# A change to a kernel

A Trainium2 kernel in Tile for eight cores. Each change is traced through the code before it is run; then its result is given, and at the end why.

## The inputs

From the reference program:

~~~python
kernel_name = 'mk_xattn_ffn_d2_seqx_r2_778531'
~~~

The reference program's inputs, by name, type and shape, before any split over the cores:

~~~text
x: bfloat16 [8, 512, 512]
ctx_768: bfloat16 [8, 512, 384]
L0_xattn_Wv: bfloat16 [256, 512]
L0_xattn_bv: bfloat16 [256]
L0_xattn_Wt: bfloat16 [256, 384]
L0_xattn_bt: bfloat16 [256]
L0_ffn_w1: bfloat16 [2048, 512]
L0_ffn_conv_w: bfloat16 [2048, 1, 3]
L0_ffn_conv_b: bfloat16 [2048]
L0_ffn_w2: bfloat16 [512, 2048]
L1_xattn_w_q: bfloat16 [512, 512]
L1_xattn_b_q: bfloat16 [512]
L1_xattn_w_k: bfloat16 [384, 512]
L1_xattn_b_k: bfloat16 [512]
L1_xattn_w_v: bfloat16 [384, 512]
L1_xattn_b_v: bfloat16 [512]
L1_xattn_w_o: bfloat16 [512, 512]
L1_xattn_b_o: bfloat16 [512]
L1_ffn_W_r: bfloat16 [512, 512]
L1_ffn_W_k: bfloat16 [512, 512]
L1_ffn_W_v: bfloat16 [512, 512]
L1_ffn_mu_r: bfloat16 [512]
L1_ffn_mu_k: bfloat16 [512]
~~~

## The kernel

This version passes the check below. Lines that stand in the diff are not repeated here, as marked.

~~~python
# ... lines 1 to 4 stand in the diff
U16 = mybir.dt.uint16
FP16 = mybir.dt.float16
ALU = mybir.AluOpType
ACT = mybir.ActivationFunctionType
AX = mybir.AxisListType
P = 128
GROUPS = [list(range(8))]
MAGIC = 12582912.0
EIGHT = ("core_a", "core_b", "hbm")
def input_shard_spec():
    return {
        "x": (EIGHT, None, None),
        "ctx_768": (EIGHT, None, None),
        "L0_ffn_w1": (EIGHT, None),
        "L0_ffn_w2": (None, EIGHT),
        "L1_ffn_W_r": (EIGHT, None),
        "L1_ffn_W_k": (EIGHT, None),
        "L1_ffn_W_v": (EIGHT, None),
    }
def kernel(tc, ins, outs):
    nc = tc.nc
    V, S, G, T = nc.vector, nc.scalar, nc.gpsimd, nc.tensor
    out = outs[0]
    with (
# ... lines 29 to 34 stand in the diff
        def w(name, shape, dt=BF16, bufs=2):
            return wp.tile(shape, dt, name=name, tag=name, bufs=bufs)
        def ca(name, shape, tag, dt=BF16):
            return cp.tile(shape, dt, name=name, tag=tag)
# ... lines 39 to 79 stand in the diff
                      ("L1_xattn_b_v", 4), ("L1_ffn_mu_r", 4), ("L1_ffn_mu_k", 4)):
# ... lines 81 to 88 stand in the diff
        nc.sync.dma_start(out=wq[:], in_=ins["L1_xattn_w_q"][:, :].rearrange("(a p) d -> p a d", p=P))
        wo = c("wo", [P, 4, 512])
        nc.sync.dma_start(out=wo[:], in_=ins["L1_xattn_w_o"][:, :].rearrange("(a p) d -> p a d", p=P))
        bo = c("bo", [P, 512])
        nc.sync.dma_start(out=bo[:], in_=ins["L1_xattn_b_o"][:].unsqueeze(0).to_broadcast([P, 512]))
        ident = c("ident", [P, P])
        make_identity(nc, ident[:])
        onesf = c("onesf", [P, P], F32)
        V.memset(onesf[:], 1.0)
        ones = c("ones", [P, P])
        V.memset(ones[:], 1.0)
        nhalf = c("nhalf", [P, 4], F32)
        G.memset(nhalf[:], -0.5)
        x3T = c("x3T", [P, 4, 514])
        G.memset(x3T[:, :, 0:2], 0.0)
        hsb = [c(f"hs{k}", [P, 2, 514]) for k in range(2)]
        for k in range(2):
            G.memset(hsb[k][:, :, 0:1], 0.0)
# ... lines 107 to 254 stand in the diff
        V.tensor_copy(vcol[:], ps[:])
        ps = one([P, 3, 16], BF16)
        for j in range(3):
            T.transpose(ps[:, j, :], cw[:].rearrange("a (p j) -> a p j", j=3)[:, :, j], ident[0:16, 0:16])
        cwc = c("cwc", [P, 16, 3])
# ... lines 260 to 299 stand in the diff
            ps = one([P, 512])
            for kt in range(3):
                T.matmul(ps[:], lhsT=wk[:, kt, m * P:(m + 1) * P], rhs=ctxT[:, kt, :], start=kt == 0, stop=kt == 2)
            S.activation(kT[:, m, :], ps[:], ACT.Identity, bias=col("L1_xattn_b_k", m))
        for i in range(4):
            ps = one([P, 512])
            for kt in range(3):
                T.matmul(ps[:], lhsT=ctxT[:, kt, i * P:(i + 1) * P], rhs=wvx[:, kt, :], start=kt == 0, stop=kt == 2)
            S.copy(out=vat[:, i, :], in_=ps[:])
        bvb = c("bvb", [P, 4, P])
        for g in range(4):
            G.tensor_copy(bvb[:, g, :], col("L1_xattn_b_v", g).to_broadcast([P, P]))
        ps = one([P, 512])
        for g in range(4):
            T.matmul(ps[:], lhsT=bvb[:, g, :], rhs=wo[:, g, :], start=g == 0, stop=g == 3)
# ... lines 315 to 335 stand in the diff
        hscb = w("hscb", [P, 4])
        with nc.allow_low_precision("scale row is applied in bf16 and inverted from the same value"):
            V.reciprocal(out=hscb[:], in_=hm[:])
        ps = one([P, 512])
        for i in range(4):
            dg = w("dg", [P, P], BF16, 4)
            V.tensor_scalar(out=dg[:], in0=ident[:], scalar1=hscb[:, i:i + 1], scalar2=None, op0=ALU.mult)
            T.matmul(ps[:, i * P:(i + 1) * P], lhsT=ones[:], rhs=dg[:], start=True, stop=True)
        hrow = c("hrow", [P, 512])
        S.copy(out=hrow[:], in_=ps[:])
        hinv = w("hinv", [P, 4], F32)
        V.reciprocal(out=hinv[:], in_=hscb[:])
        V.tensor_scalar(out=hinv[:], in0=hinv[:], scalar1=mean[:, 1:2], scalar2=None, op0=ALU.mult)
        hq = hsil
        for m in range(16):
            h16 = w("h16", [P, 512], FP16)
            V.tensor_tensor(out=h16[:], in0=hsil[:, m, :], in1=hrow[:], op=ALU.mult)
            V.tensor_scalar(out=hq[:, m, :], in0=h16[:], scalar1=MAGIC, scalar2=MAGIC, op0=ALU.add, op1=ALU.subtract)
        x2b = ca("x2b", [P, 4, 512], "pro", F32)
        x2T = ca("x2T", [P, 4, 512], "xT")
        qT = ca("qT", [P, 4, 512], "xqT")
        oT = ca("oT", [P, 4, 512], "x_sb")
        sc = 1.0 / float(32.0 ** 0.5)
        def down(ch):
            pd = big([P, 2, 512])
            for m in range(16):
                for ii in range(2):
                    i = ch * 2 + ii
                    T.matmul(pd[:, ii, :], lhsT=hq[:, m, i * P:(i + 1) * P], rhs=w2T[:, m // 2, (m % 2) * 512:(m % 2 + 1) * 512], start=m == 0, stop=m == 15)
            for ii in range(2):
                i = ch * 2 + ii
# ... lines 367 to 374 stand in the diff
                for a in range(2):
                    for kt in range(4):
# ... lines 377 to 456 stand in the diff
~~~

## The check

Each version is built for the chip and then run in the instruction-level simulator with its race detector on. The run must end, and the outputs must be finite and agree with the reference within bounds. A version can fail by a data race, a semaphore race, a deadlock, NaN or inf, wrong values, a read of memory that it has not written, or a refusal by the build. The simulator fills memory that was never written with NaN and refuses most reads of bytes that still belong to an earlier tile. Tile gives a tile its slot at its first write; tiles of one tag take their slots in the order in which the code first writes them, while other ready work may be reordered; a deadlock over slots is found when the kernel is built. The race detector takes semaphore waits and drains, with what follows from them, as order. Queue order serves between TensorE's matmuls and transposes, except in the row-tile case below; on another engine it does not order a compute instruction's write after an earlier compute instruction's read, whatever the distance. It also counts as data races, when nothing orders them, two engines on one PSUM bank and 32-partition quadrant, reads included; two matmuls from different row tiles of one tiling mode into one bank and quadrant; and two Pool instructions in which different Q7 cores both read or both write the same 16 partitions, the cores being counted from each operand's start partition. A wait on an engine's compute instruction covers its earlier compute instructions. Most reads of SBUF or PSUM bytes last written under another tensor's name are refused, padding included.

## Change 1, to the kernel above

~~~diff
--- before.py
+++ after.py
@@ -1,4 +1,5 @@
-from concourse import mybir, bass
+from contextlib import ExitStack
+from concourse import mybir
 from concourse.masks import make_identity
 F32 = mybir.dt.float32
 BF16 = mybir.dt.bfloat16
@@ -29,6 +30,7 @@
         tc.sbuf_pool(name="const", bufs=1) as cp,
         tc.sbuf_pool(name="work", bufs=2) as wp,
         tc.psum_pool(name="ps", bufs=1) as pp,
+        ExitStack() as stack,
     ):
         def c(name, shape, dt=BF16):
             return cp.tile(shape, dt, name=name, tag=name)
@@ -39,41 +41,40 @@
         def f512(name="f512"):
             return wp.tile([P, 512], F32, name=name, tag="f512", bufs=4)
         def big(shape, dt=F32):
-            return pp.tile(shape, dt, name="big", tag="big", bufs=3)
+            return pp.tile(shape, dt, name="big", tag="big", bufs=2)
         def one(shape, dt=F32):
-            return pp.tile(shape, dt, name="one", tag="one", bufs=2)
-        def gather(dst, src):
-            with tc.collective(replica_groups=GROUPS, shared_outs=[dst], sems=1) as cc:
-                (rs,) = cc.sems
-                inc = cc.remote_dma_broadcast_einops(dst, src, remote_sem=rs, repeat="R p f -> S p R f")
-                cc.wait_inc(rs, inc, acquire=[dst])
-        pro = ca("pro", [P, 4, 1024], "pro")
-        w1s = pro[:, 0].rearrange("p (a d) -> p a d", a=2)
-        nc.sync.dma_start(out=w1s, in_=ins["L0_ffn_w1"][:, :].rearrange("(a p) d -> p a d", p=P))
-        w2s = pro[:, 1].rearrange("p (a d) -> p a d", a=4)
-        nc.scalar.dma_start(out=w2s, in_=ins["L0_ffn_w2"][:, :].rearrange("(a p) h -> p a h", p=P))
+            return pp.tile(shape, dt, name="one", tag="one", bufs=4)
+        def send(cc, k, dst, src):
+            return cc.remote_dma_broadcast_einops(dst, src, remote_sem=cc.sems[k], repeat="R p f -> S p R f")
         x_sb = ca("x_sb", [P, 4, 512], "x_sb")
         xr_ = ins["x"][0].rearrange("(i p) d -> p i d", p=P)
         nc.sync.dma_start(out=x_sb[:, 0:2, :], in_=xr_[:, 0:2, :])
-        nc.sync.dma_start(out=x_sb[:, 2:4, :], in_=xr_[:, 2:4, :])
         ctx = c("ctx", [P, 4, 384])
         nc.scalar.dma_start(out=ctx[:], in_=ins["ctx_768"][0].rearrange("(i p) d -> p i d", p=P))
+        nc.sync.dma_start(out=x_sb[:, 2:4, :], in_=xr_[:, 2:4, :])
+        Wt = c("Wt", [P, 2, 384])
+        nc.scalar.dma_start(out=Wt[:], in_=ins["L0_xattn_Wt"][:, :].rearrange("(a p) d -> p a d", p=P))
         Wv = c("Wv", [P, 2, 512])
         nc.sync.dma_start(out=Wv[:], in_=ins["L0_xattn_Wv"][:, :].rearrange("(a p) d -> p a d", p=P))
-        Wt = c("Wt", [P, 2, 384])
-        nc.scalar.dma_start(out=Wt[:], in_=ins["L0_xattn_Wt"][:, :].rearrange("(a p) d -> p a d", p=P))
-        vo = {}
+        pro = ca("pro", [P, 4, 1024], "pro")
+        w1s = pro[:, 0].rearrange("p (a d) -> p a d", a=2)
+        nc.scalar.dma_start(out=w1s, in_=ins["L0_ffn_w1"][:, :].rearrange("(a p) d -> p a d", p=P))
+        w2s = pro[:, 1].rearrange("p (a d) -> p a d", a=4)
+        nc.sync.dma_start(out=w2s, in_=ins["L0_ffn_w2"][:, :].rearrange("(a p) h -> p a h", p=P))
         vecs0 = c("vecs0", [4, P])
-        nc.sync.dma_start(out=vecs0[0:2, :], in_=ins["L0_xattn_bv"][:].rearrange("(a p) -> a p", p=P))
-        nc.sync.dma_start(out=vecs0[2:4, :], in_=ins["L0_xattn_bt"][:].rearrange("(a p) -> a p", p=P))
+        nc.gpsimd.dma_start(out=vecs0[0:2, :], in_=ins["L0_xattn_bv"][:].rearrange("(a p) -> a p", p=P))
+        nc.gpsimd.dma_start(out=vecs0[2:4, :], in_=ins["L0_xattn_bt"][:].rearrange("(a p) -> a p", p=P))
         wrk = c("wrk", [P, 512])
         nc.scalar.dma_start(out=wrk[0:64, :], in_=ins["L1_ffn_W_r"][:, :])
-        nc.scalar.dma_start(out=wrk[64:128, :], in_=ins["L1_ffn_W_k"][:, :])
+        nc.sync.dma_start(out=wrk[64:128, :], in_=ins["L1_ffn_W_k"][:, :])
         wvv = c("wvv", [64, 512])
-        nc.scalar.dma_start(out=wvv[:], in_=ins["L1_ffn_W_v"][:, :])
+        nc.sync.dma_start(out=wvv[:], in_=ins["L1_ffn_W_v"][:, :])
         cw = c("cw", [16, 384])
         nc.sync.dma_start(out=cw[:], in_=ins["L0_ffn_conv_w"][:, :, :].rearrange("(a p) o j -> a (p o j)", p=P))
+        wk = c("wk", [P, 3, 512])
+        nc.sync.dma_start(out=wk[:], in_=ins["L1_xattn_w_k"][:, :].rearrange("(a p) d -> p a d", p=P))
         NV = 36
+        vo = {}
         vecs = c("vecs", [NV, P])
         r0 = 0
         for nm, n in (("L0_ffn_conv_b", 16), ("L1_xattn_b_k", 4), ("L1_xattn_b_q", 4),
@@ -81,8 +82,6 @@
             nc.sync.dma_start(out=vecs[r0:r0 + n, :], in_=ins[nm][:].rearrange("(a p) -> a p", p=P))
             vo[nm] = r0
             r0 += n
-        wk = c("wk", [P, 3, 512])
-        nc.sync.dma_start(out=wk[:], in_=ins["L1_xattn_w_k"][:, :].rearrange("(a p) d -> p a d", p=P))
         wvx = c("wvx", [P, 3, 512])
         nc.sync.dma_start(out=wvx[:], in_=ins["L1_xattn_w_v"][:, :].rearrange("(a p) d -> p a d", p=P))
         wq = c("wq", [P, 4, 512])
@@ -107,148 +106,174 @@
             G.memset(hsb[k][:, :, 513:514], 0.0)
         def col(nm, i):
             return vcol[:, vo[nm] + i:vo[nm] + i + 1]
-        w12T = cp.tile([P, 16, 1024], BF16, name="w12T", tag="w12T")
-        w1T = w12T[:, 0:8, :]
-        w2T = w12T[:, 8:16, :]
-        wffT = c("wffT", [P, 8, 768])
-        mean = c("mean", [P, 2], F32)
-        th = c("th", [P, 2], F32)
-        nth = c("nth", [P, 2], F32)
-        w1raw = pro[:, 2]
-        w2raw = pro[:, 3]
-        with tc.high_priority():
-            pabs = c("pabs", [P, 2], F32)
-            junk = w("ta", [P, 1024], BF16, 3)
-            V.tensor_reduce(out=pabs[:, 0:1], in_=pro[:, 0], axis=AX.X, op=ALU.add, apply_absolute_value=True)
-            S.activation(junk[:], pro[:, 1], ACT.Abs, accum_out=pabs[:, 1:2])
-            ps = one([P, 2])
-            T.matmul(ps[0:16, :], lhsT=onesf[:, 0:16], rhs=pabs[:], start=True, stop=True)
-            tot = c("tot", [16, 2], F32)
-            V.tensor_copy(tot[:], ps[0:16, :])
-            totg = c("totg", [16, 8, 2], F32)
-            gather(totg[:], tot[:])
-            tsum = c("tsum", [1, 2], F32)
-            V.tensor_reduce(out=tsum[:], in_=totg[0:1].rearrange("p r f -> p f r"), axis=AX.X, op=ALU.add)
-            ps = one([P, 2])
-            T.matmul(ps[:], lhsT=onesf[0:1, :], rhs=tsum[:], start=True, stop=True)
-            V.tensor_scalar(out=th[:], in0=ps[:], scalar1=0.5 / (2048 * 512), scalar2=0.5e-5, op0=ALU.mult, op1=ALU.max)
-            V.tensor_scalar(out=nth[:], in0=th[:], scalar1=-1.0, scalar2=None, op0=ALU.mult)
-            V.tensor_scalar(out=mean[:], in0=th[:], scalar1=2.0, scalar2=None, op0=ALU.mult)
-            ps = big([P, 4, 256], BF16)
-            for kt in range(4):
-                for a in range(2):
-                    T.transpose(ps[:, kt, a * P:(a + 1) * P], w1s[:, a, kt * P:(kt + 1) * P], ident[:])
-            S.copy(out=w1raw.rearrange("p (a d) -> p a d", a=4), in_=ps[:])
-            ps = big([P, 2, 512], BF16)
-            for hh in range(2):
-                for a in range(4):
-                    T.transpose(ps[:, hh, a * P:(a + 1) * P], w2s[:, a, hh * P:(hh + 1) * P], ident[:])
-            S.copy(out=w2raw.rearrange("p (a d) -> p a d", a=2), in_=ps[:])
-            for k, raw in ((0, w1raw), (1, w2raw)):
-                flat = raw
-                ta = w("ta", [P, 1024], BF16, 3)
-                tb = w("ta", [P, 1024], BF16, 3)
-                V.tensor_scalar(out=ta[:], in0=flat, scalar1=th[:, k:k + 1], scalar2=None, op0=ALU.is_gt)
-                V.tensor_scalar(out=tb[:], in0=flat, scalar1=nth[:, k:k + 1], scalar2=None, op0=ALU.is_lt)
-                V.tensor_tensor(out=ta[:], in0=ta[:], in1=tb[:], op=ALU.subtract)
-                gather((w1T, w2T)[k], ta[:])
-        def ln_stats(s, nm):
-            st = w("bnst", [P, 6], F32, 4)
-            V.bn_stats(out=st[:], in_=s)
-            mv = w("mv", [P, 2], F32, 6)
-            V.bn_aggr(out=mv[:], in_=st[:])
-            rstd = w("rstd", [P, 2], F32, 6)
-            G.tensor_scalar(out=rstd[:, 1:2], in0=mv[:, 1:2], scalar1=1e-5, scalar2=None, op0=ALU.add)
-            G.tensor_tensor(out=rstd[:, 0:1], in0=rstd[:, 1:2], in1=nhalf[:, 0:1], op=ALU.pow)
-            return mv[:, 0:1], rstd[:, 0:1]
         def ev(eng, dst, src):
             if eng is S:
                 S.copy(out=dst, in_=src)
             else:
                 V.tensor_copy(dst, src)
-        def transpose_tile(dst, src, nk, eng):
-            ps = one([P, nk, P], BF16)
-            for kt in range(nk):
-                T.transpose(ps[:, kt, :], src[:, kt * P:(kt + 1) * P], ident[:])
-            ev(eng, dst, ps[:])
-        def norm_transposed(dst, src, eng):
-            m, r = ln_stats(src, "n")
-            xn = w("xn", [P, 512], BF16, 3)
-            V.tensor_scalar(out=xn[:], in0=src, scalar1=m, scalar2=r, op0=ALU.subtract, op1=ALU.mult)
-            transpose_tile(dst, xn, 4, eng)
+        def normed(srcs):
+            n = len(srcs)
+            mv = w("mv", [P, 2, 2], F32, 6)
+            for k, s in enumerate(srcs):
+                st = w("bnst", [P, 6], F32, 4)
+                V.bn_stats(out=st[:], in_=s)
+                V.bn_aggr(out=mv[:, k, :], in_=st[:])
+            rstd = w("rstd", [P, 2, 2], F32, 6)
+            G.tensor_scalar(out=rstd[:, 1, 0:n], in0=mv[:, 0:n, 1], scalar1=1e-5, scalar2=None, op0=ALU.add)
+            G.tensor_tensor(out=rstd[:, 0, 0:n], in0=rstd[:, 1, 0:n], in1=nhalf[:, 0:n], op=ALU.pow)
+            xns = []
+            for k, s in enumerate(srcs):
+                xn = w("xn", [P, 512], BF16, 4)
+                V.tensor_scalar(out=xn[:], in0=s, scalar1=mv[:, k, 0:1], scalar2=rstd[:, 0, k:k + 1], op0=ALU.subtract, op1=ALU.mult)
+                xns.append(xn)
+            return xns
+        def flip(dst, srcs, nk, eng):
+            n = len(srcs)
+            ps = one([P, nk, n, P], BF16)
+            for i, s in enumerate(srcs):
+                for kt in range(nk):
+                    T.transpose(ps[:, kt, i, :], s[:, kt * P:(kt + 1) * P], ident[:])
+            ev(eng, dst, ps[:].rearrange("p k n f -> p k (n f)"))
         vps = one([P, 4], BF16)
+        ctxT = c("ctxT", [P, 3, 512])
+        xT = ca("xT", [P, 4, 512], "xT")
+        WtT = c("WtT", [P, 3, 256])
+        WvT = c("WvT", [P, 4, 256])
+        xn01 = normed([x_sb[:, i, :] for i in (0, 1)])
+        flip(ctxT[:, :, 0:256], [ctx[:, i, :] for i in (0, 1)], 3, S)
+        flip(ctxT[:, :, 256:512], [ctx[:, i, :] for i in (2, 3)], 3, S)
+        flip(xT[:, :, 0:256], xn01, 4, S)
+        xn23 = normed([x_sb[:, i, :] for i in (2, 3)])
+        flip(WtT[:], [Wt[:, a, :] for a in range(2)], 3, V)
         T.transpose(vps[:], vecs0[:], ident[0:4, 0:4])
         bvt = c("bvt", [P, 4], F32)
         V.tensor_copy(bvt[:], vps[:])
-        xT = ca("xT", [P, 4, 512], "xT")
-        for i in range(4):
-            norm_transposed(xT[:, :, i * P:(i + 1) * P], x_sb[:, i, :], S)
-        WvT = c("WvT", [P, 4, 256])
-        for a in range(2):
-            transpose_tile(WvT[:, :, a * P:(a + 1) * P], Wv[:, a, :], 4, V)
-        ctxT = c("ctxT", [P, 3, 512])
-        for i in range(4):
-            transpose_tile(ctxT[:, :, i * P:(i + 1) * P], ctx[:, i, :], 3, S)
-        WtT = c("WtT", [P, 3, 256])
-        for a in range(2):
-            transpose_tile(WtT[:, :, a * P:(a + 1) * P], Wt[:, a, :], 3, V)
-        tT = c("tT", [P, 2, 512])
-        tT2 = w("ta", [P, 2, 512], BF16, 3)
-        vT = c("vT", [P, 2, 512])
-        vT2 = w("ta", [P, 2, 512], BF16, 3)
-        for b0, dst, wT, src, nk in ((2, tT, WtT, ctxT, 3), (0, vT, WvT, xT, 4)):
+        flip(xT[:, :, 256:512], xn23, 4, S)
+        flip(WvT[:], [Wv[:, a, :] for a in range(2)], 4, V)
+        pabs = c("pabs", [P, 2], F32)
+        junk = w("ta", [P, 1024], BF16, 3)
+        S.activation(junk[:], pro[:, 0], ACT.Abs, accum_out=pabs[:, 0:1])
+        junk = w("ta", [P, 1024], BF16, 3)
+        S.activation(junk[:], pro[:, 1], ACT.Abs, accum_out=pabs[:, 1:2])
+        ps = one([P, 2])
+        T.matmul(ps[0:16, :], lhsT=onesf[:, 0:16], rhs=pabs[:], start=True, stop=True)
+        tot = c("tot", [16, 2], F32)
+        V.tensor_copy(tot[:], ps[0:16, :])
+        totg = c("totg", [16, 8, 2], F32)
+        with tc.collective(replica_groups=GROUPS, shared_outs=[totg[:]], sems=1) as cc:
+            inc = send(cc, 0, totg[:], tot[:])
+            cc.wait_inc(cc.sems[0], inc, acquire=[totg[:]])
+        def project(dst, b0, wT, src, nk):
             ps = big([P, 2, 512])
             for m in range(2):
                 for kt in range(nk):
                     T.matmul(ps[:, m, :], lhsT=wT[:, kt, m * P:(m + 1) * P], rhs=src[:, kt, :], start=kt == 0, stop=kt == nk - 1)
-                if b0 == 0:
+                if m == 0:
                     S.activation(dst[:, m, :], ps[:, m, :], ACT.Identity, bias=bvt[:, b0 + m:b0 + m + 1])
                 else:
                     V.tensor_scalar(out=dst[:, m, :], in0=ps[:, m, :], scalar1=bvt[:, b0 + m:b0 + m + 1], scalar2=None, op0=ALU.add)
-        G.tensor_tensor(out=tT2[:], in0=tT[:], in1=tT[:], op=ALU.mult)
-        V.tensor_tensor(out=vT2[:], in0=vT[:], in1=vT[:], op=ALU.mult)
-        ps = one([P, 512])
-        for m in range(2):
-            T.matmul(ps[:], lhsT=ones[:], rhs=tT2[:, m, :], start=m == 0, stop=m == 1)
-        lnt = f512()
-        V.tensor_scalar(out=lnt[:], in0=ps[:], scalar1=1e-18, scalar2=None, op0=ALU.max)
-        S.activation(lnt[:], lnt[:], ACT.Ln)
-        rt = c("rt", [P, 512], F32)
-        S.activation(rt[:], lnt[:], ACT.Exp, scale=-0.5)
-        ps = one([P, 4])
+        def inv_norm(nm, y):
+            y2 = w("ta", [P, 2, 512], BF16, 3)
+            V.tensor_tensor(out=y2[:], in0=y[:], in1=y[:], op=ALU.mult)
+            ps = one([P, 4])
+            for i in range(4):
+                for m in range(2):
+                    T.matmul(ps[:, i:i + 1], lhsT=y2[:, m, i * P:(i + 1) * P], rhs=ones[:, 0:1], start=m == 0, stop=m == 1)
+            ss = c(nm + "s", [P, 4], F32)
+            V.tensor_scalar(out=ss[:], in0=ps[:], scalar1=1e-30, scalar2=None, op0=ALU.max)
+            r = c(nm + "r", [P, 4], F32)
+            G.tensor_tensor(out=r[:], in0=ss[:], in1=nhalf[:], op=ALU.pow)
+            return ss, r
+        tT = c("tT", [P, 2, 512])
+        vT = c("vT", [P, 2, 512])
+        project(tT, 2, WtT, ctxT, 3)
+        ts_, rt = inv_norm("t", tT)
+        project(vT, 0, WvT, xT, 4)
+        vs_, rv = inv_norm("v", vT)
+        rtp = one([P, 512])
         for i in range(4):
-            for m in range(2):
-                T.matmul(ps[:, i:i + 1], lhsT=vT2[:, m, i * P:(i + 1) * P], rhs=ones[:, 0:1], start=m == 0, stop=m == 1)
-        lnv = c("lnv", [P, 4], F32)
-        V.tensor_scalar(out=lnv[:], in0=ps[:], scalar1=1e-30, scalar2=None, op0=ALU.max)
-        rv = c("rv", [P, 4], F32)
-        G.tensor_tensor(out=rv[:], in0=lnv[:], in1=nhalf[:], op=ALU.pow)
+            dg = w("dgf", [P, P], F32, 2)
+            V.tensor_scalar(out=dg[:], in0=ident[:], scalar1=rt[:, i:i + 1], scalar2=None, op0=ALU.mult)
+            T.matmul(rtp[:, i * P:(i + 1) * P], lhsT=onesf[:], rhs=dg[:], start=True, stop=True)
+        si = c("si", [P, 4], F32)
+        V.scalar_tensor_tensor(out=si[:], in0=vs_[:], scalar=1e8, in1=rv[:], op0=ALU.mult, op1=ALU.mult)
+        w1raw = pro[:, 2]
+        w2raw = pro[:, 3]
+        ps = one([P, 4, 2, P], BF16)
+        for kt in range(4):
+            for a in range(2):
+                T.transpose(ps[:, kt, a, :], w1s[:, a, kt * P:(kt + 1) * P], ident[:])
+        S.copy(out=w1raw, in_=ps[:].rearrange("p k a f -> p (k a f)"))
+        ps = one([P, 2, 4, P], BF16)
+        for hh in range(2):
+            for a in range(4):
+                T.transpose(ps[:, hh, a, :], w2s[:, a, hh * P:(hh + 1) * P], ident[:])
+        S.copy(out=w2raw, in_=ps[:].rearrange("p k a f -> p (k a f)"))
+        tsum = c("tsum", [1, 2], F32)
+        V.tensor_reduce(out=tsum[:], in_=totg[0:1].rearrange("p r f -> p f r"), axis=AX.X, op=ALU.add)
+        ps = one([P, 2])
+        T.matmul(ps[:], lhsT=onesf[0:1, :], rhs=tsum[:], start=True, stop=True)
+        th = c("th", [P, 2], F32)
+        V.tensor_scalar(out=th[:], in0=ps[:], scalar1=0.5 / (2048 * 512), scalar2=0.5e-5, op0=ALU.mult, op1=ALU.max)
+        nth = c("nth", [P, 2], F32)
+        V.tensor_scalar(out=nth[:], in0=th[:], scalar1=-1.0, scalar2=None, op0=ALU.mult)
+        mean = c("mean", [P, 2], F32)
+        V.tensor_scalar(out=mean[:], in0=th[:], scalar1=2.0, scalar2=None, op0=ALU.mult)
+        w12T = cp.tile([P, 16, 1024], BF16, name="w12T", tag="w12T")
+        w1T = w12T[:, 0:8, :]
+        w2T = w12T[:, 8:16, :]
+        wffT = c("wffT", [P, 8, 768])
+        def ternary(k, flat):
+            ta = w("ta", [P, 1024], BF16, 3)
+            tb = w("ta", [P, 1024], BF16, 3)
+            V.tensor_scalar(out=ta[:], in0=flat, scalar1=th[:, k:k + 1], scalar2=None, op0=ALU.is_gt)
+            V.tensor_scalar(out=tb[:], in0=flat, scalar1=nth[:, k:k + 1], scalar2=None, op0=ALU.is_lt)
+            t = c(f"tern{k}", [P, 1024])
+            V.tensor_tensor(out=t[:], in0=ta[:], in1=tb[:], op=ALU.subtract)
+            return t[:]
+        wcc = stack.enter_context(tc.collective(replica_groups=GROUPS, shared_outs=[w1T, w2T, wffT[:]], sems=3))
+        inc1 = send(wcc, 0, w1T, ternary(0, w1raw))
         x1 = c("x1", [P, 4, 512], F32)
         xqT = ca("xqT", [P, 4, 512], "xqT")
-        for i in range(4):
-            if i % 2 == 0:
-                psd = big([P, 2, 512])
-            for m in range(2):
-                T.matmul(psd[:, i % 2, :], lhsT=vT[:, m, i * P:(i + 1) * P], rhs=tT[:, m, :], start=m == 0, stop=m == 1)
-            rr = f512()
-            G.tensor_scalar(out=rr[:], in0=rt[:], scalar1=rv[:, i:i + 1], scalar2=1e8, op0=ALU.mult, op1=ALU.min)
-            V.tensor_tensor(out=rr[:], in0=psd[:, i % 2, :], in1=rr[:], op=ALU.mult)
-            V.tensor_tensor(out=x1[:, i, :], in0=rr[:], in1=x_sb[:, i, :], op=ALU.add)
-            m_, r_ = ln_stats(x1[:, i, :], "q")
-            nm_ = w("nm", [P, 1], F32, 4)
-            V.tensor_scalar(out=nm_[:], in0=m_, scalar1=-1.0, scalar2=None, op0=ALU.mult)
-            d = f512()
-            S.activation(d[:], x1[:, i, :], ACT.Identity, bias=nm_[:])
-            am = w("am", [P, 4], F32, 4)
-            V.tensor_reduce(out=am[:, 0:1], in_=d[:], axis=AX.X, op=ALU.max, apply_absolute_value=True)
-            V.tensor_scalar(out=am[:, 1:2], in0=am[:, 0:1], scalar1=r_, scalar2=1e-5, op0=ALU.mult, op1=ALU.max)
-            V.tensor_scalar(out=am[:, 1:2], in0=am[:, 1:2], scalar1=1.0 / 127.0, scalar2=None, op0=ALU.mult)
-            V.reciprocal(out=am[:, 2:3], in_=am[:, 1:2])
-            V.tensor_scalar(out=am[:, 3:4], in0=am[:, 2:3], scalar1=r_, scalar2=None, op0=ALU.mult)
-            V.tensor_scalar(out=d[:], in0=d[:], scalar1=am[:, 3:4], scalar2=MAGIC, op0=ALU.mult, op1=ALU.add)
-            xq = w("xn", [P, 512], BF16, 3)
-            V.tensor_scalar(out=xq[:], in0=d[:], scalar1=MAGIC, scalar2=am[:, 1:2], op0=ALU.subtract, op1=ALU.mult)
-            transpose_tile(xqT[:, :, i * P:(i + 1) * P], xq, 4, S)
+        sm = c("sm", [P, 4, 8], F32)
+        psds = []
+        for pr in range(2):
+            psd = big([P, 2, 512])
+            for a in range(2):
+                i = pr * 2 + a
+                for m in range(2):
+                    T.matmul(psd[:, a, :], lhsT=vT[:, m, i * P:(i + 1) * P], rhs=tT[:, m, :], start=m == 0, stop=m == 1)
+                psds.append(psd[:, a, :])
+        for pr in range(2):
+            tl = (pr * 2, pr * 2 + 1)
+            ds = {}
+            for i in tl:
+                A = f512()
+                V.scalar_tensor_tensor(out=A[:], in0=rtp[:], scalar=si[:, i:i + 1], in1=psds[i], op0=ALU.min, op1=ALU.mult)
+                V.scalar_tensor_tensor(out=x1[:, i, :], in0=A[:], scalar=rv[:, i:i + 1], in1=x_sb[:, i, :], op0=ALU.mult, op1=ALU.add, accum_out=sm[:, i, 0:1])
+                V.tensor_scalar(out=sm[:, i, 1:2], in0=sm[:, i, 0:1], scalar1=-1.0 / 512, scalar2=None, op0=ALU.mult)
+                d = ds[i] = f512()
+                S.activation(d[:], x1[:, i, :], ACT.Identity, bias=sm[:, i, 1:2])
+                jk = w("jk", [P, 512])
+                S.activation(jk[:], d[:], ACT.Square, accum_out=sm[:, i, 2:3])
+                G.tensor_scalar(out=sm[:, i, 3:4], in0=sm[:, i, 2:3], scalar1=1.0 / 512, scalar2=1e-5, op0=ALU.mult, op1=ALU.add)
+                G.tensor_tensor(out=sm[:, i, 3:4], in0=sm[:, i, 3:4], in1=nhalf[:, 0:1], op=ALU.pow)
+                V.tensor_reduce(out=sm[:, i, 4:5], in_=d[:], axis=AX.X, op=ALU.max, apply_absolute_value=True)
+            lo, hi = tl[0], tl[1] + 1
+            r_ = sm[:, lo:hi, 3]
+            V.tensor_tensor(out=sm[:, lo:hi, 5], in0=sm[:, lo:hi, 4], in1=r_, op=ALU.mult)
+            V.tensor_scalar(out=sm[:, lo:hi, 5], in0=sm[:, lo:hi, 5], scalar1=1e-5, scalar2=1.0 / 127.0, op0=ALU.max, op1=ALU.mult)
+            V.reciprocal(out=sm[:, lo:hi, 6], in_=sm[:, lo:hi, 5])
+            V.tensor_tensor(out=sm[:, lo:hi, 7], in0=sm[:, lo:hi, 6], in1=r_, op=ALU.mult)
+            xqs = []
+            for i in tl:
+                d = ds[i]
+                V.tensor_scalar(out=d[:], in0=d[:], scalar1=sm[:, i, 7:8], scalar2=MAGIC, op0=ALU.mult, op1=ALU.add)
+                xq = w("xn", [P, 512], BF16, 4)
+                V.tensor_scalar(out=xq[:], in0=d[:], scalar1=MAGIC, scalar2=sm[:, i, 5:6], op0=ALU.subtract, op1=ALU.mult)
+                xqs.append(xq)
+            flip(xqT[:, :, lo * P:hi * P], xqs, 4, S)
+        inc2 = send(wcc, 1, w2T, ternary(1, w2raw))
         ps = one([P, NV], BF16)
         T.transpose(ps[:], vecs[:], ident[0:NV, 0:NV])
         vcol = c("vcol", [P, NV], F32)
@@ -260,40 +285,54 @@
         V.tensor_copy(cwc[:], ps[:].rearrange("p j m -> p m j"))
         cws = c("cws", [P, 16, 3], F32)
         V.tensor_scalar(out=cws[:], in0=cwc[:], scalar1=mean[:, 0:1], scalar2=None, op0=ALU.mult)
-        diag = c("diag", [P, 8, 3, P])
-        for mp in range(0, 8, 2):
+        PEC = (0, 2, 4, 6, 7)
+        diag = c("diag", [P, 2 * len(PEC), 3, P])
+        for k, mp in enumerate(PEC):
             m = mp * 2
-            G.tensor_tensor(out=diag[:, mp:mp + 2], in0=ident[:].unsqueeze(1).unsqueeze(1).to_broadcast([P, 2, 3, P]),
+            G.tensor_tensor(out=diag[:, 2 * k:2 * k + 2], in0=ident[:].unsqueeze(1).unsqueeze(1).to_broadcast([P, 2, 3, P]),
                             in1=cwc[:, m:m + 2, :].unsqueeze(3).to_broadcast([P, 2, 3, P]), op=ALU.mult)
+        wcc.wait_inc(wcc.sems[0], inc1, acquire=[w1T])
         hsil = ca("hsil", [P, 16, 512], "hsil")
         hmax = c("hmax", [P, 2, 512])
+        def silu_max(mp, a, src, **kw):
+            m = mp * 2 + a
+            S.activation(hsil[:, m, :], src, ACT.Silu, **kw)
+            if mp < 7 and a == 0:
+                return
+            lo = m if mp == 7 else m - 1
+            n = m + 1 - lo
+            hcur = hsil[:, lo:m + 1, :]
+            ab = hmax if mp == 0 else w("ta", [P, 2, 512], BF16, 3)
+            V.tensor_scalar(out=ab[:, 0:n].bitcast(U16), in0=hcur.bitcast(U16), scalar1=0x7FFF, scalar2=None, op0=ALU.bitwise_and)
+            if mp > 0:
+                V.tensor_tensor(out=hmax[:, 0:n], in0=hmax[:, 0:n], in1=ab[:, 0:n], op=ALU.max)
+            if mp == 6:
+                V.tensor_tensor(out=hmax[:, 0, :], in0=hmax[:, 0, :], in1=hmax[:, 1, :], op=ALU.max)
         for mp in range(8):
             ps = big([P, 2, 512])
             for a in range(2):
                 for kt in range(4):
                     T.matmul(ps[:, a, :], lhsT=w1T[:, mp, kt * 256 + a * P:kt * 256 + (a + 1) * P], rhs=xqT[:, kt, :], start=kt == 0, stop=kt == 3)
-            if mp % 2 == 0:
-                hs = hsb[(mp // 2) % 2]
+            if mp in PEC:
+                k = PEC.index(mp)
+                hs = hsb[k % 2]
                 S.activation(hs[:, :, 1:513], ps[:], ACT.Identity, scale=mean[:, 0:1])
-                ps = big([P, 2, 512])
                 for a in range(2):
-                    m = mp * 2 + a
+                    pc = one([P, 512])
                     for j in range(3):
-                        T.matmul(ps[:, a, :], lhsT=diag[:, mp + a, j, :], rhs=hs[:, a, j:j + 512], start=j == 0, stop=j == 2)
-                    S.activation(hsil[:, m, :], ps[:, a, :], ACT.Silu, bias=col("L0_ffn_conv_b", m))
+                        T.matmul(pc[:], lhsT=diag[:, 2 * k + a, j, :], rhs=hs[:, a, j:j + 512], start=j == 0, stop=j == 2)
+                    silu_max(mp, a, pc[:], bias=col("L0_ffn_conv_b", mp * 2 + a))
             else:
+                ys = []
                 for a in range(2):
                     m = mp * 2 + a
                     y = f512()
                     S.activation(y[:], ps[:, a, :], ACT.Identity, scale=cws[:, m, 1:2], bias=col("L0_ffn_conv_b", m))
                     V.scalar_tensor_tensor(out=y[:, 1:512], in0=ps[:, a, 0:511], scalar=cws[:, m, 0:1], in1=y[:, 1:512], op0=ALU.mult, op1=ALU.add)
                     V.scalar_tensor_tensor(out=y[:, 0:511], in0=ps[:, a, 1:512], scalar=cws[:, m, 2:3], in1=y[:, 0:511], op0=ALU.mult, op1=ALU.add)
-                    S.activation(hsil[:, m, :], y[:], ACT.Silu)
-            hcur = hsil[:, mp * 2:mp * 2 + 2, :]
-            ab = hmax if mp == 0 else w("ta", [P, 2, 512], BF16, 3)
-            V.tensor_scalar(out=ab[:].bitcast(U16), in0=hcur.bitcast(U16), scalar1=0x7FFF, scalar2=None, op0=ALU.bitwise_and)
-            if mp > 0:
-                V.tensor_tensor(out=hmax[:], in0=hmax[:], in1=ab[:], op=ALU.max)
+                    ys.append(y)
+                for a in range(2):
+                    silu_max(mp, a, ys[a][:])
         kT = c("kT", [P, 4, 512])
         vat = c("vat", [P, 4, 512])
         for m in range(4):
@@ -315,21 +354,22 @@
         bof = c("bof", [P, 512], F32)
         V.tensor_tensor(out=bof[:], in0=ps[:], in1=bo[:], op=ALU.add)
         wffr = c("wffr", [P, 4, 192])
-        ps = big([P, 4, 256], BF16)
+        ps = one([P, 4, 256], BF16)
         for kt in range(4):
             T.transpose(ps[:, kt, 0:P], wrk[:, kt * P:(kt + 1) * P], ident[:])
             T.transpose(ps[:, kt, P:P + 64], wvv[:, kt * P:(kt + 1) * P], ident[0:64, 0:64])
         S.copy(out=wffr[:], in_=ps[:, :, 0:192])
-        gather(wffT[:], wffr[:].rearrange("p a d -> p (a d)"))
+        inc3 = send(wcc, 2, wffT[:], wffr[:].rearrange("p a d -> p (a d)"))
+        wcc.wait_inc(wcc.sems[1], inc2, acquire=[w2T])
+        wcc.wait_inc(wcc.sems[2], inc3, acquire=[wffT[:]])
+        stack.close()
         wf = wffT[:].rearrange("p r (k q f) -> p r k q f", k=4, q=3)
         wkf = c("wkf", [P, 4, 512])
         for kt in range(4):
             G.tensor_copy(wkf[:, kt, :].rearrange("p (r f) -> p r f", r=8), wf[:, :, kt, 1, :])
-        hmx = c("hmx", [P, 512])
-        V.tensor_tensor(out=hmx[:], in0=hmax[:, 0, :], in1=hmax[:, 1, :], op=ALU.max)
         ps = one([P, 4, P], BF16)
         for i in range(4):
-            T.transpose(ps[:, i, :], hmx[:, i * P:(i + 1) * P], ident[:])
+            T.transpose(ps[:, i, :], hmax[:, 0, i * P:(i + 1) * P], ident[:])
         hm = w("hm", [P, 4], F32)
         V.tensor_reduce(out=hm[:], in_=ps[:], axis=AX.X, op=ALU.max)
         V.tensor_scalar(out=hm[:], in0=hm[:], scalar1=1e-5, scalar2=1.0 / 127.0, op0=ALU.max, op1=ALU.mult)
@@ -367,8 +407,9 @@
                 V.scalar_tensor_tensor(out=x1[:, i, :], in0=pd[:, ii, :], scalar=hinv[:, i:i + 1], in1=x1[:, i, :], op0=ALU.mult, op1=ALU.add)
         def queries(ch):
             cs = slice(ch * 256, ch * 256 + 256)
+            xns = normed([x1[:, i, :] for i in (ch * 2, ch * 2 + 1)])
+            flip(x2T[:, :, cs], xns, 4, V)
             for i in (ch * 2, ch * 2 + 1):
-                norm_transposed(x2T[:, :, i * P:(i + 1) * P], x1[:, i, :], V)
                 G.tensor_tensor(out=x2b[:, i, :], in0=x1[:, i, :], in1=bof[:], op=ALU.add)
             for mm in range(2):
                 ps = one([P, 2, 256])
@@ -377,80 +418,123 @@
                         T.matmul(ps[:, a, :], lhsT=wq[:, kt, (mm * 2 + a) * P:(mm * 2 + a + 1) * P], rhs=x2T[:, kt, cs], start=kt == 0, stop=kt == 3)
                 for a in range(2):
                     V.tensor_scalar(out=qT[:, mm * 2 + a, cs], in0=ps[:, a, :], scalar1=col("L1_xattn_b_q", mm * 2 + a), scalar2=None, op0=ALU.add)
-        def attention(ch):
-            cs = slice(ch * 256, ch * 256 + 256)
+        def attention(t0, n):
+            cs = slice(t0, t0 + n)
+            nb = 512 // n
             for g in range(4):
                 po = one([P, 2, 256])
                 last = {}
                 pts = {}
-                for kp in range(2):
-                    pss = [big([P, 2, 2, 256]) for _ in range(2)]
-                    for b in range(2):
-                        kt = kp * 2 + b
+                for kp in range(4 // nb):
+                    pss = [big([P, 2, nb, n]) for _ in range(2)]
+                    for b in range(nb):
+                        kt = kp * nb + b
                         for j in range(4):
                             T.matmul(pss[j // 2][:, j % 2, b, :], lhsT=kT[j * 32:(j + 1) * 32, g, kt * P:(kt + 1) * P], rhs=qT[j * 32:(j + 1) * 32, g, cs], start=True, stop=True)
                     for hp in range(2):
-                        pt = w("pt", [P, 2, 2, 256], BF16, 6)
+                        pt = w("pt", [P, 2, nb, n], BF16, 6)
                         S.activation(pt[:], pss[hp][:], ACT.Exp, scale=sc)
-                        pts[kp, hp] = pt
-                    for b in range(2):
-                        kt = kp * 2 + b
+                        for b in range(nb):
+                            for j in (hp * 2, hp * 2 + 1):
+                                pts[kp * nb + b, j] = pt[:, j % 2, b, :]
+                    for b in range(nb):
+                        kt = kp * nb + b
                         for j in range(4):
                             hd = (g * 4 + j) * 32
-                            last[j] = T.matmul(po[j * 32:(j + 1) * 32, 0, :], lhsT=vat[:, kt, hd:hd + 32], rhs=pts[kp, j // 2][:, j % 2, b, :], start=kt == 0, stop=kt == 3)
+                            last[j] = T.matmul(po[j * 32:(j + 1) * 32, 0, 0:n], lhsT=vat[:, kt, hd:hd + 32], rhs=pts[kt, j], start=kt == 0, stop=kt == 3)
                 for kt in range(4):
                     for j in range(4):
-                        mm = T.matmul(po[j * 32:(j + 1) * 32, 1, :], lhsT=ones[:, 0:32], rhs=pts[kt // 2, j // 2][:, j % 2, kt % 2, :], start=kt == 0, stop=kt == 3)
+                        mm = T.matmul(po[j * 32:(j + 1) * 32, 1, 0:n], lhsT=ones[:, 0:32], rhs=pts[kt, j], start=kt == 0, stop=kt == 3)
                         if kt == 0:
                             tc.add_manual_dep(mm.ins, last[j].ins.name, mybir.DependencyInfo(mybir.DependencyClass.NoSync, mybir.DependencyReason.DATA), reason="one accumulation group at a time in a bank")
                 rs_ = w("rs", [P, 256], F32)
-                V.reciprocal(out=rs_[:], in_=po[:, 1, :])
-                V.tensor_tensor(out=oT[:, g, cs], in0=po[:, 0, :], in1=rs_[:], op=ALU.mult)
+                V.reciprocal(out=rs_[:, 0:n], in_=po[:, 1, 0:n])
+                V.tensor_tensor(out=oT[:, g, cs], in0=po[:, 0, 0:n], in1=rs_[:, 0:n], op=ALU.mult)
         x3 = x1
         late = ca("late", [P, 16, 512], "hsil")
-        xrT, xkT, kact, fin = (late[:, 4 * k:4 * k + 4, :] for k in range(4))
-        allf = cp.tile([P, 4, 8, 512], BF16, name="allf", tag="w12T")
-        def tail(ch, eng):
-            cs = slice(ch * 256, ch * 256 + 256)
-            for i in (ch * 2, ch * 2 + 1):
+        xrT, xkT, kact = (late[:, 4 * k:4 * k + 4, :] for k in range(3))
+        fin = late[:, 12:16, :].rearrange("p i d -> p (i d)")
+        allf = cp.tile([P, 16384], BF16, name="allf", tag="w12T")
+        def tail(t0, n, hot):
+            cs = slice(t0, t0 + n)
+            tl = range(t0 // P, (t0 + n) // P)
+            pss = []
+            for i in tl:
                 ps = one([P, 512])
                 for g in range(4):
                     T.matmul(ps[:], lhsT=oT[:, g, i * P:(i + 1) * P], rhs=wo[:, g, :], start=g == 0, stop=g == 3)
+                pss.append(ps)
+            for i, ps in zip(tl, pss):
                 V.tensor_tensor(out=x3[:, i, :], in0=ps[:], in1=x2b[:, i, :], op=ALU.add)
-                norm_transposed(x3T[:, :, 2 + i * P:2 + (i + 1) * P], x3[:, i, :], eng)
-            dif = w("ta", [P, 4, 256], BF16, 3)
-            prev = x3T[:, :, 1 + ch * 256:257 + ch * 256]
-            G.tensor_tensor(out=dif[:], in0=x3T[:, :, 2 + ch * 256:258 + ch * 256], in1=prev, op=ALU.subtract)
+            xns = normed([x3[:, i, :] for i in tl])
+            flip(x3T[:, :, 2 + t0:2 + t0 + n], xns, 4, S if hot else V)
+            dif = w("dif", [P, 4, 256], BF16, 2)[:, :, 0:n]
+            cur, prev = x3T[:, :, 2 + t0:2 + t0 + n], x3T[:, :, 1 + t0:1 + t0 + n]
+            V.tensor_tensor(out=dif, in0=cur, in1=prev, op=ALU.subtract)
             for kt in range(4):
                 V.scalar_tensor_tensor(out=xkT[:, kt, cs], in0=dif[:, kt, :], scalar=col("L1_ffn_mu_k", kt), in1=prev[:, kt, :], op0=ALU.mult, op1=ALU.add)
-            for kt in range(4):
-                V.scalar_tensor_tensor(out=xrT[:, kt, cs], in0=dif[:, kt, :], scalar=col("L1_ffn_mu_r", kt), in1=prev[:, kt, :], op0=ALU.mult, op1=ALU.add)
-            for mm in range(2):
-                ps = one([P, 2, 256])
-                for a in range(2):
+            if hot:
+                for kt in range(4):
+                    V.scalar_tensor_tensor(out=xrT[:, kt, cs], in0=dif[:, kt, :], scalar=col("L1_ffn_mu_r", kt), in1=prev[:, kt, :], op0=ALU.mult, op1=ALU.add)
+            else:
+                G.tensor_tensor(out=dif, in0=dif, in1=vcol[:, vo["L1_ffn_mu_r"]:vo["L1_ffn_mu_r"] + 4].unsqueeze(2).to_broadcast([P, 4, n]), op=ALU.mult)
+                G.tensor_tensor(out=xrT[:, :, cs], in0=dif, in1=prev, op=ALU.add)
+            mb = 512 // n
+            for mm in range(4 // mb):
+                ps = one([P, mb, n])
+                for a in range(mb):
                     for kt in range(4):
-                        T.matmul(ps[:, a, :], lhsT=wkf[:, kt, (mm * 2 + a) * P:(mm * 2 + a + 1) * P], rhs=xkT[:, kt, cs], start=kt == 0, stop=kt == 3)
-                kr = w("kr", [P, 2, 256])
-                V.tensor_scalar(out=kr[:], in0=ps[:], scalar1=0.0, scalar2=None, op0=ALU.max)
-                V.tensor_tensor(out=kact[:, mm * 2:mm * 2 + 2, cs], in0=kr[:], in1=kr[:], op=ALU.mult)
-            for i in (ch * 2, ch * 2 + 1):
+                        T.matmul(ps[:, a, :], lhsT=wkf[:, kt, (mm * mb + a) * P:(mm * mb + a + 1) * P], rhs=xkT[:, kt, cs], start=kt == 0, stop=kt == 3)
+                kr = w("kr", [P, mb, n])
+                if hot:
+                    S.activation(kr[:], ps[:], ACT.Relu)
+                else:
+                    V.tensor_scalar(out=kr[:], in0=ps[:], scalar1=0.0, scalar2=None, op0=ALU.max)
+                V.tensor_tensor(out=kact[:, mm * mb:(mm + 1) * mb, cs], in0=kr[:], in1=kr[:], op=ALU.mult)
+            rts = []
+            for i in tl:
                 ps = one([P, 512])
                 for kt in range(4):
                     T.matmul(ps[:], lhsT=xrT[:, kt, i * P:(i + 1) * P], rhs=wf[:, :, kt, 0, :], start=kt == 0, stop=kt == 3)
                 rt_ = f512()
                 S.activation(rt_[:], ps[:], ACT.Tanh, scale=0.5)
+                rts.append(rt_)
+            for i, rt_ in zip(tl, rts):
                 ps = one([P, 512])
                 for kt in range(4):
                     T.matmul(ps[:], lhsT=kact[:, kt, i * P:(i + 1) * P], rhs=wf[:, :, kt, 2, :], start=kt == 0, stop=kt == 3)
                 V.scalar_tensor_tensor(out=rt_[:], in0=rt_[:], scalar=1.0, in1=ps[:], op0=ALU.add, op1=ALU.mult)
-                V.scalar_tensor_tensor(out=fin[:, i, :], in0=rt_[:], scalar=0.5, in1=x3[:, i, :], op0=ALU.mult, op1=ALU.add)
-                gather(allf[:, i], fin[:, i, :])
-                nc.sync.dma_start(out=out[:, i * P:(i + 1) * P, :].rearrange("r p d -> p r d"), in_=allf[:, i])
+                V.scalar_tensor_tensor(out=fin[:, i * 512:(i + 1) * 512], in0=rt_[:], scalar=0.5, in1=x3[:, i, :], op0=ALU.mult, op1=ALU.add)
+        chunks = ((0, 256), (256, 128), (384, 128))
+        fcc = [None]
+        incs = {}
+        def slot(k):
+            t0, n = chunks[k]
+            return allf[:, t0 * 32:(t0 + n) * 32].rearrange("p (r f) -> p r f", r=8)
+        def put(k):
+            t0, n = chunks[k]
+            if fcc[0] is None:
+                fcc[0] = stack.enter_context(tc.collective(replica_groups=GROUPS, shared_outs=[slot(j) for j in range(len(chunks))], sems=len(chunks)))
+            incs[k] = send(fcc[0], k, slot(k), fin[:, t0 * 4:(t0 + n) * 4])
+        def get(k):
+            t0, n = chunks[k]
+            fcc[0].wait_inc(fcc[0].sems[k], incs[k], acquire=[slot(k)])
+            for i in range(n // P):
+                nc.sync.dma_start(out=out[:, t0 + i * P:t0 + (i + 1) * P, :].rearrange("r p d -> p r d"), in_=slot(k).rearrange("p r (i d) -> p r i d", d=512)[:, :, i, :])
         down(0)
         queries(0)
-        attention(0)
         down(1)
+        attention(*chunks[0])
         queries(1)
-        tail(0, V)
-        attention(1)
-        tail(1, S)
+        tail(*chunks[0], False)
+        put(0)
+        attention(*chunks[1])
+        attention(*chunks[2])
+        get(0)
+        tail(*chunks[1], True)
+        put(1)
+        tail(*chunks[2], True)
+        put(2)
+        get(1)
+        get(2)
+        stack.close()
~~~

### Trace

1. The diff in order.
   - Imports: `bass` is dropped and `ExitStack` added; `stack` is entered after the pools.
   - PSUM: `big` goes from 3 to 2 slots, `one` from 2 to 4. `gather` becomes `send`.
   - Loads are reordered over sync, scalar and gpsimd queues.
   - `norm_transposed` becomes `normed` plus `flip`; `xn` has 4 slots.
   - `inv_norm`, `dgf`, `rtp`, `si`, `tern0/1`, `sm` and `jk` are new; `rt` as a [P,512] row is gone.
   - `wcc` holds three sends open, with `w1T`, `w2T` and `wffT` as outputs.
   - `PEC` makes `diag` ten blocks; `silu_max` folds `hmax`; `hmx` is gone.
   - Attention and tail run on chunks 256, 128, 128; `dif` has its own tag; `allf` is flat and sent through `fcc`.

2. PSUM space. `big` holds at most [P,2,512] fp32 = 4096 B, two banks, times 2 = 4 banks. `one` holds at most 2048 B (`[P, 4, 2, P]` BF16, `[P, 512]` fp32), times 4 = 4 banks. The total is 8 of 8.

3. Slot cycles. Are two `psds` tiles in two `big` slots a deadlock? Both are read in the loop that follows, from `rtp`, `si` and `x_sb`, none of which needs a further `big` tile. `rtp` holds one of four `one` slots while the transposes, the `tsum` product and `flip(xqT...)` use the others in turn. For `f512`, A0, d0, A1, d1 fill four slots; A2 takes A0's after `x1[:, 0]`, and d2 takes A1's after `x1[:, 1]`. Attention at n=256 keeps 4 of 6 `pt` slots per g. No cycle.

4. `silu_max`. At mp=0, a=1: lo=0, n=2, `ab = hmax` writes both halves. At mp=3: m=7, lo=6, n=2. At mp=6: n=2, then half 1 folds into half 0. At mp=7 each a has n=1 and updates half 0 only. The later transpose reads `hmax[:, 0, ...]`, so all 16 blocks count. `diag[:, 2 * k + a]` reaches index 9 of 10. Closed.

5. Attention for n=128: nb=4, one kp trip, `pss` is [P,2,4,128], two banks each. Row tile j writes `pss[j // 2][:, j % 2, b, :]`, so four row tiles have four banks. `po[j * 32:(j + 1) * 32, 0, 0:n]` is quadrant j; the ones group starts after `last[j]` by the manual dependency. The pair index `pts[kp * nb + b, j]` covers kt 0 to 3. Closed.

6. Collectives. `inc1`, `inc2` and `inc3` each have their own semaphore of `wcc`; w1T is acquired before the mp loop, w2T and wffT before `wf` and `down`. `stack.close()` precedes `fcc`. `allf` takes the `w12T` slot after both `down` calls. Slots: chunk 0 is 0 to 8192, chunk 1 8192 to 12288, chunk 2 12288 to 16384, each 8·n·4 elements. `fin` slices 0:1024, 1024:1536, 1536:2048 match. No mismatch.

7. Operands of the new residual. `rtp = one([P, 512])` is PSUM and `psds.append(psd[:, a, :])` is PSUM. The line is `V.scalar_tensor_tensor(out=A[:], in0=rtp[:], scalar=si[:, i:i + 1], in1=psds[i], op0=ALU.min, op1=ALU.mult)`. Is this legal? The Trainium skill (PSUM — Partial Sum Buffer) says a VectorE instruction may take at most one tensor input from PSUM, and that with two the second is read as zeros with no error. Before the change `rr` was copied through SBUF, so only one input was PSUM. On the chip's rule A becomes 0 and `x1` becomes `x_sb`; layer 0 attention is lost. The algebra itself is right: min(rt, 1e8·sqrt(vs))·dot·rv equals min(rt·rv, 1e8)·dot. Whether the build refuses the operand pair is not shown.

8. SBUF space. All tiles are visible, so the sum can be formed, in bytes per partition, rounded to 32. Const pool, loads and constants: x_sb 4096, ctx 3072, Wt 1536, Wv 2048, pro 8192, vecs0 256, wrk 1024, wvv 1024, cw 768, wk 3072, vecs 256, wvx 3072, wq 4096, wo 4096, bo 1024, ident 256, onesf 512, ones 256, nhalf 32, x3T 4128, hs0 and hs1 4160. Subtotal 46976.

9. Const pool, rest: ctxT 3072, xT 4096, WtT 1536, WvT 2048, bvt/pabs/tot 96, totg 64, tT and vT 4096, four norm columns 128, si 32, tsum/th/nth/mean 128, w12T 32768, wffT 12288, tern0/1 4096, x1 8192, xqT 4096, sm 128, vcol 160, cwc 96, cws 192, diag 7680, hsil 16384, hmax 2048, kT 4096, vat 4096, bvb 1024, bof 2048, wffr 1536, wkf 4096, hrow 1024. Running total 168320. The shared tags (`late`, `allf`, `x2b`, `x2T`, `qT`, `oT`) add nothing.

10. Work pool: f512 8192, mv 192, bnst 128, rstd 192, xn 4096, ta 6144, dgf 1024, jk 2048, hm/hscb/hinv 192, dg 1024, h16 2048, pt 12288, rs 2048, dif 4096, kr 2048. Total 45760. Together 214080.

11. Limit. The Trainium skill (SBUF — State Buffer) gives 224 KiB active less 16 KiB descriptor scratch, about 208 KiB = 212992. The sum is 1088 B above it. Does the earlier version resolve this as a wrong constant? It lacked tern (4096), two diag blocks (1536), one xn (1024), jk (2048), dgf (1024) and dif (4096), and had rt and hmx (3072) and a few small tiles: about 203 KB, under the limit. So the passing code does not contradict it. The new gpsimd loads of `vecs0` use the scratch as well.

12. Remaining places. `bass` appears on no printed line. `scalar_tensor_tensor` with `accum_out=sm[:, i, 0:1]` sums x1, and -1/512 gives the negative mean. Partial tiles `mv` and `rstd` at n=1 are read only in written columns. Engines and memories fit: no Pool operand is PSUM.

13. Weighing. Two faults stand. The space sum exceeds usable SBUF by about 1 KiB, met at build on every schedule. The two-PSUM-input instruction breaks an operand rule, met at build if checked, otherwise as wrong values. The build comes first in both readings, so a refusal is forecast, with wrong values as the alternative; the margin on space is thin.

Verdict before the run: the build refuses it (chance of passing: 23 in 100).

### Result

The version was refused by the build.

~~~text
AssertionError: scalar_tensor_tensor: in0 and in1 cannot both be in PSUM; an instruction reads at most one non-scalar input from PSUM (copy one to SBUF first)
~~~

## Trying a fix

Step 7 found it: `in0=rtp[:]` and `in1=psds[i]` are the two PSUM operands the message names. One must pass through SBUF; one copy of `rtp` serves all four tiles. Steps 8 to 11 put space at 214080 B against 212992, so the copy borrows the `hmax` slot, `jk` goes to `ta`, and `bof` to `WvT`.

~~~diff
--- before.py
+++ after.py
@@ -196,4 +196,6 @@
             V.tensor_scalar(out=dg[:], in0=ident[:], scalar1=rt[:, i:i + 1], scalar2=None, op0=ALU.mult)
             T.matmul(rtp[:, i * P:(i + 1) * P], lhsT=onesf[:], rhs=dg[:], start=True, stop=True)
+        rtrow = ca("rtrow", [P, 512], "hmax", F32)
+        S.copy(out=rtrow[:], in_=rtp[:])
         si = c("si", [P, 4], F32)
         V.scalar_tensor_tensor(out=si[:], in0=vs_[:], scalar=1e8, in1=rv[:], op0=ALU.mult, op1=ALU.mult)
@@ -250,10 +252,10 @@
             for i in tl:
                 A = f512()
-                V.scalar_tensor_tensor(out=A[:], in0=rtp[:], scalar=si[:, i:i + 1], in1=psds[i], op0=ALU.min, op1=ALU.mult)
+                V.scalar_tensor_tensor(out=A[:], in0=rtrow[:], scalar=si[:, i:i + 1], in1=psds[i], op0=ALU.min, op1=ALU.mult)
                 V.scalar_tensor_tensor(out=x1[:, i, :], in0=A[:], scalar=rv[:, i:i + 1], in1=x_sb[:, i, :], op0=ALU.mult, op1=ALU.add, accum_out=sm[:, i, 0:1])
                 V.tensor_scalar(out=sm[:, i, 1:2], in0=sm[:, i, 0:1], scalar1=-1.0 / 512, scalar2=None, op0=ALU.mult)
                 d = ds[i] = f512()
                 S.activation(d[:], x1[:, i, :], ACT.Identity, bias=sm[:, i, 1:2])
-                jk = w("jk", [P, 512])
+                jk = w("ta", [P, 512], BF16, 3)
                 S.activation(jk[:], d[:], ACT.Square, accum_out=sm[:, i, 2:3])
                 G.tensor_scalar(out=sm[:, i, 3:4], in0=sm[:, i, 2:3], scalar1=1.0 / 512, scalar2=1e-5, op0=ALU.mult, op1=ALU.add)
@@ -352,5 +354,5 @@
         for g in range(4):
             T.matmul(ps[:], lhsT=bvb[:, g, :], rhs=wo[:, g, :], start=g == 0, stop=g == 3)
-        bof = c("bof", [P, 512], F32)
+        bof = ca("bof", [P, 512], "WvT", F32)
         V.tensor_tensor(out=bof[:], in0=ps[:], in1=bo[:], op=ALU.add)
         wffr = c("wffr", [P, 4, 192])
~~~

`A` now has one PSUM input, and no other printed VectorE line has two. The total falls by 2048 B each for `jk` and `bof`, to 209984 B, below 212992. `rtrow` is dead before `hmax` is written, `WvT` before `bof`, and each `jk` tile in `ta` is released without needing a later one, so no slot cycle appears. The first refusal may have hidden faults: `accum_out` on `scalar_tensor_tensor`, or the long-open collectives. Chance of passing: 60 in 100.

The patched version passed the check.

The run confirms that one PSUM-to-SBUF copy satisfies the operand rule; the patched version was not run on a chip. The patch cures the fault and keeps the new residual. It gives up `jk`'s own two slots, so `jk` now takes turns in `ta`. The moves of `jk` and `bof` were not tested alone, so nothing shows that either was needed. No other printed VectorE line has two PSUM tensor inputs.

## Why change 1 failed

The rule that decides the case is that a VectorE instruction may take at most one tensor input from PSUM. The Trainium skill (PSUM — Partial Sum Buffer) states it; a per-partition scalar does not count, so `si[:, i:i + 1]` plays no part.

Before the change the PSUM product was multiplied by `rr`, which `G.tensor_scalar` computed in SBUF from the SBUF row `rt`. That kept the pair legal until the row became a matmul result read in place.

On a chip. The build refuses this version, so no program exists and nothing reaches a chip.

The trace in hindsight. Step 7 decided it. Its doubt, "Whether the build refuses the operand pair is not shown", is settled by the message: the build does.

False in step 7: "`rr` was copied through SBUF". The old `rr` was computed by `G.tensor_scalar` from `rt`, which was already an SBUF tile; `rr` was not a copy.

The space total of 214080 bytes in step 10 recounts correctly and is 1088 above 212992. The message does not test it, so the refusal for space, which step 13 counts as a standing fault, remains unconfirmed. The patched version is at 209984 by the same count, 3008 under that figure, so its pass does not show whether the failing version's total would have been refused.

To carry over. When a change replaces an SBUF operand of a VectorE instruction by a matmul result read in place, check which memory the other tensor input is in: at most one may be in PSUM, and per-partition scalars do not count.
